# A change to a kernel

A Trainium2 kernel in raw Bass. Each change is traced through the code before it is run; then its result is given, and at the end why.

## The inputs

From the reference program:

~~~python
kernel_name = 'mk_xattn_seq_d1_seqx_r4_0fcf36'
~~~

The reference program's inputs, by name, type and shape:

~~~text
x: float32 [16, 256, 512]
ctx_2048: float32 [16, 256, 512]
L0_xattn_Wq: float32 [256, 256]
L0_xattn_Wk: float32 [256, 256]
L0_xattn_Wv: float32 [256, 256]
L0_xattn_Wo: float32 [256, 256]
L0_xattn_ln_q_g: float32 [256]
L0_xattn_ln_q_b: float32 [256]
L0_xattn_ln_kv_g: float32 [256]
L0_xattn_ln_kv_b: float32 [256]
L0_xattn_ffn_ln_g: float32 [256]
L0_xattn_ffn_ln_b: float32 [256]
L0_xattn_W1: float32 [256, 512]
L0_xattn_b1: float32 [512]
L0_xattn_W2: float32 [512, 256]
L0_xattn_b2: float32 [256]
~~~

## The kernel

This version passes the check below. Parts that the changes do not touch are left out, as marked.

~~~python
from contextlib import ExitStack
import concourse.bass as bass
from concourse import mybir
F32 = mybir.dt.float32
F32R = mybir.dt.float32r
ALU = mybir.AluOpType
ACT = mybir.ActivationFunctionType
AX_X = mybir.AxisListType.X
P = 128
D = 16
HG = 4
EPS = 1e-5
TERMS = 4
REST = TERMS * D
MROW = P - 2
DMA = 16
def xattn_kernel(nc, x, ctx_in, Wq, Wk, Wv, Wo, ln_q_g, ln_q_b, ln_kv_g, ln_kv_b,
                 ffn_g, ffn_b, W1, b1, W2, b2, pos, out):
    B, C, T = x.shape
    H = C // D
    CT = C // P
    KC = T // P
    NG = H // HG
    STEPS = NG * KC
    UNITS = STEPS * HG
    F = W1.shape[1]
    FT = F // P
    LEAD = KC + 2
    STACK = TERMS * DMA
    SCALE = float(D) ** -0.5
    HPT = H // CT
    PAIR = HG // CT
    def head(g, j):
        return j % CT * HPT + g * PAIR + j // CT
    r_dram = nc.dram_tensor("r_scratch", [B, C, T], F32, kind="Internal").ap()
    ctx_dram = nc.dram_tensor("ctx_scratch", [B, H, 2 * D, T], F32, kind="Internal").ap()
    inv_dram = nc.dram_tensor("inv_scratch", [B, H, T], F32, kind="Internal").ap()
    with ExitStack() as es:
        def sb(name, shape, dt=F32):
            return es.enter_context(nc.sbuf_tensor(name, shape, dt))
        def bank(name, shape=(P, 512)):
            return es.enter_context(nc.psum_tensor(name, list(shape), F32))
        def sem(name):
            return es.enter_context(nc.semaphore(name))
# ... lines 45 to 102 left out
        rest_done = {"k": sem("k_ln_lo"), "q": sem("q_ln_lo")}
        proj = {"k": sem("k_proj"), "q": sem("q_proj")}
        hi_done = {"k": sem("k_hi"), "q": sem("q_hi")}
        lo_done = {"k": sem("k_lo"), "q": sem("q_lo")}
        stacked = [sem(f"stacked{g}_{i}") for g in range(NG) for i in range(PAIR)]
        v_made = sem("v_made")
        v_done = sem("v_done")
        mx_made = sem("mx_made")
# ... lines 111 to 132 left out
        def wait_apart(eng, semaphore, value):
            if not isinstance(value, int):
                value = eng.to_reg(value)
            eng.wait_ge(consts, 1)
            eng.wait_ge(semaphore, value)
        def unit_of(b, s, j):
            return b * UNITS + s * HG + j
# ... lines 140 to 172 left out
        def zero(b):
            return isinstance(b, int) and b == 0
        def turns(eng, turn):
            turn(0, 0)
            turn(1, 1)
            with eng.Fori(1, B // 2 - 1) as i:
                turn(2 * i, 0)
                turn(2 * i + 1, 1)
            turn(B - 2, 0)
            turn(B - 1, 1)
        def is_last(b):
            return isinstance(b, int) and b == B - 1
        with nc.Block() as block:
            @block.sync
            def _(sp):
                def load(b, n):
                    if not (isinstance(b, int) and b == 0):
                        wait_apart(sp, tr_in[n], b * 2)
                    d = {"k": ctx_in, "q": x}[n]
                    sp.dma_start(src[n][:, :, :], d[b].rearrange("(t p) n -> p t n", p=P)
                                 ).then_inc(loaded[n], DMA)
                def fill_stack(b, g):
                    wait_apart(sp, lo_done["k"], b * 2 + 2)
                    wait_apart(sp, lo_done["q"], b * 2 + 2)
                    if not (isinstance(b, int) and b == 0):
                        wait_apart(sp, sc_made, unit_of(b, (g + 1) * KC, 0) - UNITS)
                    for i in range(PAIR):
# ... lines 200 to 206 left out
                def store_pv(b, g):
                    wait_apart(sp, pv_out, b * NG + g + 1)
                    sp.dma_start(ctx_dram[b, g * HG:(g + 1) * HG].rearrange("h r n -> (h r) n"),
                                 pv_sb[:, g % 2, :]).then_inc(pv_stored[g], DMA)
                def load_ctx(b):
                    for g in range(NG):
                        wait_apart(sp, pv_stored[g], (b + 1) * DMA)
                    sp.dma_start(sums[:, :], ctx_dram[b, :, D, :].rearrange("h (a n) -> h a n", a=P // H)
                                 ).then_inc(sums_loaded, DMA)
                    if not (isinstance(b, int) and b == 0):
                        wait_apart(sp, wo_made, b * CT)
                    for t in range(CT):
                        sp.dma_start(ctx_raw[:, t, :], ctx_dram[b].rearrange("(h t) r n -> t h r n", t=CT)[t, :, 0:D, :]
                                     ).then_inc(ctx_loaded, DMA)
                def spread_inverse(b):
                    wait_apart(sp, inverted, b + 1)
                    sp.dma_start(inv_dram[b].rearrange("h (a n) -> h a n", a=P // H), sums[:, :]
                                 ).then_inc(inv_stored, DMA)
                    wait_apart(sp, inv_stored, (b + 1) * DMA)
                    for t in range(CT):
                        sp.dma_start(inv_sum[:, t, :], inv_dram[b].rearrange("(h t) n -> t h n", t=CT)[t]
                                     .unsqueeze(1).to_broadcast([HPT, D, T])).then_inc(inv_loaded, DMA)
                def store_r(b):
                    wait_apart(sp, r_done, b * CT + CT)
                    sp.dma_start(r_dram[b].rearrange("(t p) n -> p t n", p=P), r_out[:, :, :]
                                 ).then_inc(r_stored, DMA)
                def save_q(b):
                    wait_apart(sp, ln_done["q"], b * 2 + 2)
                    if not (isinstance(b, int) and b == 0):
                        wait_apart(sp, q_kept, b * DMA)
                    sp.dma_start(q_mid[:, :, :], ln["q"][:, :, :]).then_inc(q_saved, DMA)
                def keep_q(b):
                    wait_apart(sp, q_saved, b * DMA + DMA)
                    if not (isinstance(b, int) and b == 0):
                        wait_apart(sp, r_done, b * CT)
                    sp.dma_start(q_res[:, :, :], q_mid[:, :, :]).then_inc(q_kept, DMA)
                def load_r(b, i):
                    if not (isinstance(b, int) and b < 2):
                        wait_apart(sp, f_tr_in, b * 2 - 2)
                        wait_apart(sp, f_kept, b - 1)
                    if isinstance(b, int) and b == 3:
                        wait_apart(sp, r_stored, B * DMA)
                    sp.dma_start(r_buf[:, i, :, :], r_dram[b].rearrange("(t p) n -> p t n", p=P)
                                 ).then_inc(r_loaded[i], DMA)
                def store(b):
                    wait_apart(sp, out_done, b * CT + CT)
                    sp.dma_start(out[b].rearrange("(t p) n -> p t n", p=P), out_buf[:, :, :]
                                 ).then_inc(out_stored, DMA)
                def batch(b, first=False, last=False, load_more=True):
                    fill_stack(b, NG - 1)
                    if not first:
                        store_pv(b - 1, NG - 1)
                        load_ctx(b - 1)
                    if load_more:
                        load(b + 2, "k")
                        load(b + 2, "q")
                    if not first:
                        spread_inverse(b - 1)
                    store_pv(b, 0)
                    if not last:
                        fill_stack(b + 1, 0)
                    store_pv(b, 1)
                    if not last:
                        fill_stack(b + 1, 1)
                        fill_stack(b + 1, 2)
                    if not first:
                        store_r(b - 1)
                    keep_q(b)
                    if not last:
                        save_q(b + 1)
                    store_pv(b, 2)
# ... lines 278 to 297 left out
                sp.dma_start(b1_col[:, :], b1.rearrange("(t p) -> p t", p=P),
                             allow_slow_non_contiguous=True).then_inc(ffw_weights, DMA)
                batch(B - 1, last=True, load_more=False)
                load_r(2, 0)
                store_pv(B - 1, NG - 1)
# ... lines 303 to 318 left out
            def _(pool):
                def add_pos(b, n):
                    pool.wait_ge(loaded[n], b * DMA + DMA)
                    pool.tensor_tensor(src[n][:, :, :], src[n][:, :, :], pe_tab[:, :, :], ALU.add
                                       ).then_inc(pos_added[n], 1)
                def inv_std(b, n):
                    wait_apart(pool, stat_done[n], b * KC + KC)
                    pool.tensor_scalar(rstd[n][:, :], mv[n][:, :, 1], EPS, None, ALU.add
                                       ).then_inc(rstd_step[n], 1)
                    pool.wait_ge(rstd_step[n], b * 2 + 1)
                    pool.tensor_tensor(rstd[n][:, :], rstd[n][:, :], neg_half[:, :], ALU.pow
                                       ).then_inc(rstd_step[n], 1)
                def normalise(b, n):
                    wait_apart(pool, rstd_step[n], b * 2 + 2)
                    for c in range(KC):
                        pool.tensor_scalar(tok[n][:, c, :], tok[n][:, c, :], mv[n][:, c, 0:1],
                                           rstd[n][:, c:c + 1], ALU.subtract, ALU.mult
                                           ).then_inc(normed[n], 1)
                def ln_rest(b, n, t):
                    wait_apart(pool, rounded[n], b * 2 + t + 1)
                    pool.tensor_tensor(ln_parts[n][:, 1, t, :], ln[n][:, t, :],
                                       ln_parts[n][:, 0, t, :].bitcast(F32), ALU.subtract
                                       ).then_inc(rest_done[n], 1)
                def tokens(b):
                    inv_std(b, "k")
                    normalise(b, "k")
                    inv_std(b, "q")
                pool.memset(ident[:, :], 0.0).then_inc(consts, 1)
# ... lines 347 to 377 left out
                for pair in stacked:
                    pool.wait_ge(pair, B * STACK)
                pool.wait_ge(ffw_weights, 3 * DMA)
                splits = ((w_1[:, :, :], w1_split), (w_2, w2_split))
                for full, split in splits:
                    pool.tensor_copy(split[0], full).then_inc(ffw_split, 1)
                for n, (full, split) in enumerate(splits):
                    pool.wait_ge(ffw_split, n + 1)
                    pool.tensor_tensor(split[1], full, split[0].bitcast(F32), ALU.subtract
                                       ).then_inc(ffw_split, 1)
                pool.wait_ge(q_kept, B * DMA)
                def inv_std_f(b):
                    wait_apart(pool, f_stat, b * KC + KC)
                    if not zero(b):
                        pool.wait_ge(f_normed, b * KC)
                    pool.tensor_scalar(rstd_f[:, :], mv_f[:, :, 1], EPS, None, ALU.add).then_inc(f_rstd, 1)
                    pool.wait_ge(f_rstd, b * 2 + 1)
                    pool.tensor_tensor(rstd_f[:, :], rstd_f[:, :], neg_half[:, :], ALU.pow
                                       ).then_inc(f_rstd, 1)
                def keep_r(b, i):
                    if not (isinstance(b, int) and b < 2):
                        wait_apart(pool, out_done, b * CT - CT)
                    wait_apart(pool, r_loaded[i], (b - i) * (DMA // 2) + DMA)
                    pool.tensor_copy(r_keep[i][:, :, :], r_buf[:, i, :, :]).then_inc(f_kept, 1)
                def turn(b, i):
                    inv_std_f(b)
                    keep_r(b, i)
                turns(pool, turn)
            @block.scalar
            def _(act):
                def take_tok(b, n, half):
                    act.wait_ge(tr_in[n], b * 2 + half + 1)
                    if half == 0 and not (isinstance(b, int) and b == 0):
                        act.wait_ge(tr_out[n], b * 2)
                    act.activation(tok[n][:, 2 * half:2 * half + 2, :], t_ps[half][:, :], ACT.Copy
                                   ).then_inc(tok_ready[n], 1)
                def take_ln(b, n, t):
                    act.wait_ge(tr_out[n], b * 2 + t + 1)
                    if t == 0 and not (isinstance(b, int) and b == 0):
                        act.wait_ge(proj[n], b * 2)
                        act.wait_ge(rest_done[n], b * 2)
                        if n == "k":
                            act.wait_ge(v_made, b * KC)
                        else:
                            act.wait_ge(q_saved, b * DMA)
                    act.activation(ln[n][:, t, :], t_ps[t][:, :], ACT.Identity,
                                   scale=gain[n][:, t:t + 1], bias=bias[n][:, t:t + 1]
                                   ).then_inc(ln_done[n], 1)
                def round_ln(b, n, t):
                    act.wait_ge(ln_done[n], b * 2 + t + 1)
                    act.activation(ln_parts[n][:, 0, t, :], ln[n][:, t, :], ACT.Copy).then_inc(rounded[n], 1)
                def take_hi(b, n, t):
                    act.wait_ge(proj[n], b * 2 + t + 1)
                    if not (isinstance(b, int) and b == 0):
                        if n == "k" and t == 0:
                            for pair in stacked:
                                act.wait_ge(pair, b * STACK)
                    act.activation(hi[n][:, t, :], qk_ps[n][:, :], ACT.Copy).then_inc(hi_done[n], 1)
                def take_v(b, c):
                    act.wait_ge(v_made, b * KC + c + 1)
                    if not (isinstance(b, int) and b == 0):
                        act.wait_ge(pv_made, b * STEPS + c + 1 - KC)
                    act.activation(v_ones[:, c, :, 0:D],
                                   xc_ps[:, 0:C].rearrange("p (h d) -> p h d", d=D), ACT.Copy
                                   ).then_inc(v_done, 1)
                def exp(b, s, j, first=False):
                    act.wait_ge(sc_made, unit_of(b, s, j) + 1)
                    if j == 0 and not (first and s < 2):
                        act.wait_ge(pv_made, b * STEPS + s - 1)
                    act.activation(probs[:, s % 2, j, :], sc_ps[j % 2][:, :], ACT.Exp, scale=SCALE
                                   ).then_inc(exp_done, 1)
                def place_max(b, g):
                    act.wait_ge(mlo_done, b * NG + g + 1)
                    act.dma_start(stacks[MROW:MROW + 2, g, 1, :, :, :].bitcast(F32),
                                 m_both[:, :].bitcast(F32)).then_inc(m_placed[g], DMA)
                def take_pv(b, g, first=False):
                    act.wait_ge(pv_made, b * STEPS + (g + 1) * KC)
                    if g >= 2:
                        act.wait_ge(pv_stored[g - 2], (b + 1) * DMA)
                    elif not first:
                        act.wait_ge(pv_stored[g + 2], b * DMA)
                    act.activation(pv_sb[:, g % 2, :], pv_ps[:, :], ACT.Copy).then_inc(pv_out, 1)
                def take_tok_f(b, half):
                    act.wait_ge(f_tr_in, b * 2 + half + 1)
                    if half == 0 and not zero(b):
                        act.wait_ge(f_tr_out, b * 2)
                    act.activation(tok_f[:, 2 * half:2 * half + 2, :], t_ps[half][:, :], ACT.Copy
                                   ).then_inc(f_tok, 1)
                def take_ln_f(b):
                    for t in range(CT):
                        act.wait_ge(f_tr_out, b * 2 + t + 1)
                        act.activation(h_hi[:, t, :], t_ps[t][:, :], ACT.Identity,
                                       scale=gf[:, t:t + 1], bias=bf[:, t:t + 1]).then_inc(f_ln, 1)
                    if not zero(b):
                        act.wait_ge(h_split, b * CT)
                    for t in range(CT):
                        act.activation(h_full[:, t, :], t_ps[t][:, :], ACT.Identity,
                                       scale=gf[:, t:t + 1], bias=bf[:, t:t + 1]).then_inc(f_ln, 1)
                def gelu(b, i, f):
                    act.wait_ge(up_made, b * FT + f + 1)
                    if f == 0 and not (isinstance(b, int) and b < 2):
                        act.wait_ge(down_made, b * CT - CT)
                    act.activation(act_hi[i][:, f, :], up_ps[f][:, :], ACT.Gelu,
                                   bias=b1_col[:, f:f + 1]).then_inc(gelu_done, 1)
                    if not zero(b):
                        act.wait_ge(act_split, b * FT - FT + f + 1)
                    act.activation(act_full[:, f, :], up_ps[f][:, :], ACT.Gelu,
                                   bias=b1_col[:, f:f + 1]).then_inc(gelu_done, 1)
                def turn(b, i):
                    gelu(b, i, 0)
                    if not is_last(b):
                        take_tok_f(b + 1, 0)
                        take_tok_f(b + 1, 1)
                    gelu(b, i, 1)
                    gelu(b, i, 2)
                    if not is_last(b):
                        take_ln_f(b + 1)
                    gelu(b, i, 3)
                def batch(b, first=False, last=False, more=True):
                    for s in range(STEPS):
                        exp(b, s, 0, first)
                        if last and s == 13:
                            take_tok_f(0, 0)
                            take_tok_f(0, 1)
                        if not last:
                            if s == 2:
                                round_ln(b + 1, "k", 0)
                            if s == 3:
                                take_ln(b + 1, "q", 0)
                            if s in (4, 6):
                                take_hi(b + 1, "k", s // 5)
                            if s in (5, 7):
                                take_hi(b + 1, "q", s // 6)
                            if s == 14:
                                take_v(b + 1, 0)
                        if s in (0, 1) and not first:
                            take_v(b, s + 1)
                        if more and s in (10, 11, 12, 13):
                            take_tok(b + 2, "k" if s < 12 else "q", s % 2)
                        exp(b, s, 1, first)
                        if s % KC == 3 and s + 1 < STEPS:
                            place_max(b, (s + 1) // KC)
                        elif s % KC == 3 and not last:
                            place_max(b + 1, 0)
                        if not last:
                            if s == 1:
                                take_ln(b + 1, "k", 0)
                            if s == 3:
                                take_ln(b + 1, "q", 1)
                            if s == 4:
                                round_ln(b + 1, "q", 1)
                        exp(b, s, 2, first)
                        if s % KC == 0 and s:
                            take_pv(b, s // KC - 1, first)
                        if s == 0 and not first:
                            take_pv(b - 1, NG - 1)
                        if not last:
                            if s == 1:
                                take_ln(b + 1, "k", 1)
                            if s == 2:
                                round_ln(b + 1, "k", 1)
                        exp(b, s, 3, first)
                        if s == 1:
                            take_v(b, 3)
                        if s == 3 and not last:
                            round_ln(b + 1, "q", 0)
                act.dma_start(w_raw["k"], Wk.rearrange("(t p) n -> p t n", p=P)).then_inc(weights, DMA)
                act.dma_start(w_raw["q"], Wq.rearrange("(t p) n -> p t n", p=P)).then_inc(weights, DMA)
                act.dma_start(w_raw["v"], Wv.rearrange("(t p) n -> p t n", p=P)).then_inc(weights, DMA)
                act.dma_start(w_o[:, :, :], Wo.rearrange("(t p) n -> p t n", p=P)).then_inc(weights, DMA)
                for dst, v in ((gq, ln_q_g), (bq, ln_q_b), (gk, ln_kv_g), (bk, ln_kv_b),
                               (gf, ffn_g), (bf, ffn_b), (b2_col, b2)):
                    act.dma_start(dst, v.rearrange("(t p) -> p t", p=P),
                                  allow_slow_non_contiguous=True).then_inc(weights, DMA)
                for n in "kq":
                    for half in range(2):
                        take_tok(0, n, half)
                act.wait_ge(weights, 11 * DMA)
                for n in "kqv":
                    act.activation(w_split[n][:, 0], w_raw[n], ACT.Copy).then_inc(w_hi_done, 1)
                for n in "kq":
                    for t in range(CT):
                        take_ln(0, n, t)
                    for t in range(CT):
                        round_ln(0, n, t)
                for n in "kq":
                    for t in range(CT):
                        take_hi(0, n, t)
                for n in "kq":
                    for half in range(2):
                        take_tok(1, n, half)
                for c in range(3):
                    take_v(0, c)
                place_max(0, 0)
                batch(0, first=True)
                with act.Fori(1, B - 2) as b:
                    batch(b)
                batch(B - 2, more=False)
                batch(B - 1, last=True, more=False)
                take_pv(B - 1, NG - 1)
                act.wait_ge(ffw_weights, 3 * DMA)
                take_ln_f(0)
                turns(act, turn)
            @block.vector
            def _(dve):
                def token_stats(b, n, c):
                    dve.wait_ge(tok_ready[n], b * 2 + c // 2 + 1)
                    dve.bn_stats(stat[n][:, c, :], tok[n][:, c, :]).then_inc(bn_done[n], 1)
                def mean_var(b, n):
                    if not (isinstance(b, int) and b == 0):
                        wait_apart(dve, normed[n], b * KC)
                    wait_apart(dve, bn_done[n], b * KC + KC)
                    for c in range(KC):
                        dve.bn_aggr(mv[n][:, c, :], stat[n][:, c, :]).then_inc(stat_done[n], 1)
                def normalise(b, n, c):
                    dve.wait_ge(rstd_step[n], b * 2 + 2)
                    dve.tensor_scalar(tok[n][:, c, :], tok[n][:, c, :], mv[n][:, c, 0:1],
                                      rstd[n][:, c:c + 1], ALU.subtract, ALU.mult
                                      ).then_inc(normed[n], 1)
                def take_lo(b, n, t):
                    dve.wait_ge(hi_done[n], b * 2 + t + 1)
                    dve.tensor_tensor(lo[n][:, t, :], qk_ps[n][:, :], hi[n][:, t, :].bitcast(F32),
                                      ALU.subtract).then_inc(lo_done[n], 1)
                def row_max(b, q, j, first=False):
                    g, c = q // KC, q % KC
                    dve.wait_ge(mx_made, unit_of(b, q, j) + 1)
                    if c == 0 and j == 0 and not (first and g < 2):
                        dve.wait_ge(mt_made, b * NG + g - 1)
                    dve.tensor_reduce(neg_max[:, g % 2, 0, j * KC + c:j * KC + c + 1], mx_ps[j % 2][:, :],
                                      AX_X, ALU.max, negate=True).then_inc(mx_done, 1)
                def repeat_max(b, g):
                    dve.wait_ge(mx_done, unit_of(b, (g + 1) * KC, 0))
                    dve.tensor_copy(neg_max[:, g % 2, 1, :], neg_max[:, g % 2, 0, :]).then_inc(mx_twice, 1)
                def split_max(b, g, first=False):
                    dve.wait_ge(mt_made, b * NG + g + 1)
                    dve.tensor_copy(m_hi[:, :], xc_ps[0:2 * HG * KC, 0:P]).then_inc(mhi_done, 1)
                    if g >= 1:
                        dve.wait_ge(m_placed[g - 1], b * DMA + DMA)
                    elif not first:
                        dve.wait_ge(m_placed[NG - 1], b * DMA)
                    dve.wait_ge(mhi_done, b * NG + g + 1)
                    dve.scalar_tensor_tensor(m_both[:, :], m_hi[:, :].bitcast(F32), lo_rows[:, 0:1],
                                             xc_ps[0:2 * HG * KC, 0:P], ALU.mult, ALU.add
                                             ).then_inc(mlo_done, 1)
                def invert_sums(b):
                    dve.wait_ge(sums_loaded, b * DMA + DMA)
                    dve.reciprocal(sums[:, :], sums[:, :]).then_inc(inverted, 1)
                def scale_ctx(b, t):
                    dve.wait_ge(ctx_loaded, (b + 1) * 2 * DMA)
                    dve.wait_ge(inv_loaded, (b + 1) * 2 * DMA)
                    dve.tensor_tensor(ctx_raw[:, t, :], ctx_raw[:, t, :], inv_sum[:, t, :], ALU.mult
                                      ).then_inc(ctx_done, 1)
                def add_q(b, t):
                    dve.wait_ge(wo_made, b * CT + t + 1)
                    if t == 0:
                        dve.wait_ge(q_kept, b * DMA + DMA)
                        if not (isinstance(b, int) and b == 0):
                            dve.wait_ge(r_stored, b * DMA)
                    dve.tensor_tensor(r_out[:, t, :], xc_ps[:, :], q_res[:, t, :], ALU.add
                                      ).then_inc(r_done, 1)
                def tokens(b, s, j):
                    if (s, j) in STATS_K:
                        token_stats(b, "k", STATS_K.index((s, j)))
                    if (s, j) in STATS_Q:
                        token_stats(b, "q", STATS_Q.index((s, j)))
                    if (s, j) in ((1, 3), (3, 3)):
                        mean_var(b, "k" if s == 1 else "q")
                    if (s, j) in NORM_Q:
                        normalise(b, "q", NORM_Q.index((s, j)))
                STATS_K = ((0, 1), (0, 3), (1, 1), (1, 3))
                STATS_Q = ((2, 1), (2, 3), (3, 1), (3, 3))
                NORM_Q = ((5, 1), (5, 3))
                def batch(b, first=False, last=False, more=True):
                    for s in range(STEPS):
                        q = s + LEAD
                        nb, nq = (b, q) if q < STEPS else (b + 1, q - STEPS)
                        for j in range(HG):
                            if q < STEPS or not last:
                                row_max(nb, nq, j, first and q < STEPS)
                            if q % KC == KC - 1 and j == HG - 1 and (q < STEPS or not last):
                                repeat_max(nb, nq // KC)
                            if not last:
                                if s == 0 and j in (1, 3):
                                    normalise(b + 1, "q", 2 + j // 2)
                                if s in (4, 6) and j == 1:
                                    take_lo(b + 1, "k", s // 5)
                                if s in (5, 7) and j == 1:
                                    take_lo(b + 1, "q", s // 6)
                            if more:
                                tokens(b + 2, s - 10, j)
                            if not first:
                                if (s, j) == (2, 1):
                                    invert_sums(b - 1)
                                if s in (5, 6) and j == 3:
                                    scale_ctx(b - 1, s - 5)
                                if s in (8, 9) and j == 1:
                                    add_q(b - 1, s - 8)
                            if s % KC == 2 and j == 3:
                                if s + 2 < STEPS:
                                    split_max(b, (s + 2) // KC)
                                elif not last:
                                    split_max(b + 1, 0)
                dve.memset(stacks[REST:P, :, 0].bitcast(F32), 1.0).then_inc(cleared, 1)
                for n in "kq":
                    for c in range(KC):
                        token_stats(0, n, c)
                    mean_var(0, n)
                for n in "kq":
                    for c in range(KC):
                        normalise(0, n, c)
                for i, n in enumerate("kqv"):
                    dve.wait_ge(w_hi_done, i + 1)
                    dve.tensor_tensor(w_split[n][:, 1], w_raw[n], w_split[n][:, 0].bitcast(F32), ALU.subtract
                                      ).then_inc(w_lo_done, 1)
                dve.memset(stacks[REST:P, :, 1].bitcast(F32), 0.0).then_inc(cleared, 1)
                for n in "kq":
                    for t in range(CT):
                        take_lo(0, n, t)
                for q in range(LEAD):
                    for j in range(HG):
                        row_max(0, q, j, True)
                        tokens(1, q, j)
                    if q == KC - 1:
                        repeat_max(0, 0)
# ... lines 702 to 705 left out
                batch(B - 2, more=False)
                batch(B - 1, last=True, more=False)
                def stats_f(b):
                    for c in range(KC):
                        dve.wait_ge(f_tok, b * 2 + c // 2 + 1)
                        dve.bn_stats(stat_f[:, c, :], tok_f[:, c, :]).then_inc(f_bn, 1)
                    for c in range(KC):
                        wait_apart(dve, f_bn, b * KC + c + 1)
                        dve.bn_aggr(mv_f[:, c, :], stat_f[:, c, :]).then_inc(f_stat, 1)
                def normalise_f(b):
                    dve.wait_ge(f_rstd, b * 2 + 2)
                    for c in range(KC):
                        dve.tensor_scalar(tok_f[:, c, :], tok_f[:, c, :], mv_f[:, c, 0:1],
                                          rstd_f[:, c:c + 1], ALU.subtract, ALU.mult
                                          ).then_inc(f_normed, 1)
                def h_rest(b):
                    for t in range(CT):
                        dve.wait_ge(f_ln, b * 2 * CT + CT + t + 1)
                        dve.tensor_tensor(h_lo[:, t, :], h_full[:, t, :], h_hi[:, t, :].bitcast(F32),
                                          ALU.subtract).then_inc(h_split, 1)
                def act_rest(b, i, f):
                    dve.wait_ge(gelu_done, (b * FT + f) * 2 + 2)
                    dve.tensor_tensor(act_lo[i][:, f, :], act_full[:, f, :], act_hi[i][:, f, :].bitcast(F32),
                                      ALU.subtract).then_inc(act_split, 1)
                def finish(b, i, t):
                    dve.wait_ge(down_made, b * CT + t + 1)
                    if t == 0 and not zero(b):
                        dve.wait_ge(out_stored, b * DMA)
                    if t == 0:
                        dve.wait_ge(f_kept, b + 1)
                    dve.scalar_tensor_tensor(out_buf[:, t, :], down_ps[t][:, :], b2_col[:, t:t + 1],
                                             r_keep[i][:, t, :], ALU.add, ALU.add).then_inc(out_done, 1)
                def turn(b, i):
# ... lines 739 to 742 left out
                    if zero(b):
                        invert_sums(B - 1)
                    else:
                        if isinstance(b, int) and b == 1:
                            add_q(B - 1, 0)
                        finish(b - 1, 1 - i, 0)
                    if not is_last(b):
                        normalise_f(b + 1)
                    act_rest(b, i, 2)
                    if isinstance(b, int) and b == 1:
                        add_q(B - 1, 1)
                    if not is_last(b):
                        h_rest(b + 1)
                    if zero(b):
                        scale_ctx(B - 1, 0)
                        scale_ctx(B - 1, 1)
                    else:
                        finish(b - 1, 1 - i, 1)
                    act_rest(b, i, 3)
# ... lines 762 to 768 left out
            def _(pe):
                def transpose_in(b, n, half):
                    if half == 0:
                        pe.wait_ge(pos_added[n], b + 1)
                    if n == "q":
                        pe.wait_ge(tok_ready["k"], b * 2 + half + 1)
                    elif not (isinstance(b, int) and b == 0):
                        pe.wait_ge(lo_done["kq"[half]], b * 2)
                    for c in range(2):
# ... lines 778 to 783 left out
                def transpose_out(b, n, t):
                    if t == 0:
                        pe.wait_ge(normed[n], b * KC + KC)
                    if n == "k":
                        pe.wait_ge(tok_ready["q"], b * 2 + t + 1)
                    else:
                        pe.wait_ge(ln_done["k"], b * 2 + t + 1)
                    for c in range(KC):
                        m = pe.transpose(t_ps[t][:, c * P:(c + 1) * P], tok[n][:, c, t * P:(t + 1) * P],
                                         ident[:, :])
                    m.then_inc(tr_out[n], 1)
                TERMS_3 = ((0, 0), (0, 1), (1, 0))
                def project(b, n, t):
                    if t == 0:
                        pe.wait_ge(rounded[n], b * 2 + 2)
                    if t == 1:
                        pe.wait_ge(lo_done[n], b * 2 + 1)
                    elif n == "k":
                        pe.wait_ge(ln_done["q"], b * 2 + 1)
                    cols = slice(t * P, (t + 1) * P)
                    for k in range(CT):
                        for part in (0, 1):
                            pe.matmul(qk_ps[n][:, :], w_split[n][:, part, k, cols], ln_parts[n][:, 0, k, :],
                                      start=(k + part == 0), stop=False)
                    if t == 0:
                        pe.wait_ge(rest_done[n], b * 2 + 2)
                    for k in range(CT):
                        m = pe.matmul(qk_ps[n][:, :], w_split[n][:, 0, k, cols], ln_parts[n][:, 1, k, :],
                                      start=False, stop=(k == CT - 1))
                    m.then_inc(proj[n], 1)
                def make_v(b, c):
                    if c == 0:
                        pe.wait_ge(ln_done["k"], b * 2 + 2)
                        if not (isinstance(b, int) and b == 0):
                            pe.wait_ge(mlo_done, b * NG)
                    elif c == 1 and not (isinstance(b, int) and b == 0):
                        pe.wait_ge(mlo_done, b * NG + 1)
                    elif c == 3 and isinstance(b, int) and b == 0:
                        pe.wait_ge(mlo_done, 1)
                    else:
                        pe.wait_ge(v_done, b * KC + c)
                    for i, (part, w_part) in enumerate(TERMS_3):
                        for k in range(CT):
                            m = pe.matmul(xc_ps[:, 0:C], ln_parts["k"][:, part, k, c * P:(c + 1) * P],
                                          w_split["v"][:, w_part, k, :],
                                          start=(i + k == 0), stop=(i == 2 and k == CT - 1))
                    m.then_inc(v_made, 1)
                def transpose_max(b, g, first=False, last=False):
                    pe.wait_ge(mx_twice, b * NG + g + 1)
                    if g == 0:
                        pe.wait_ge(v_done, b * KC + (3 if first else 1))
                    elif g == 1:
                        pe.wait_ge(v_done, b * KC + KC)
                    elif g == 3 and not first:
                        pe.wait_ge(r_done, b * CT)
                    else:
                        pe.wait_ge(mlo_done, b * NG + g)
                    pe.transpose(xc_ps[0:2 * HG * KC, 0:P], neg_max[:, g % 2, :, :], ident[:, :]
                                 ).then_inc(mt_made, 1)
                def max_scores(b, q, j, fresh=False):
                    g, c = q // KC, q % KC
                    if c == 0 and j % CT == 0:
                        pe.wait_ge(stacked[PAIR * g + j // CT], b * STACK + STACK)
                    if not (fresh and q == 0 and j < 2):
                        pe.wait_ge(mx_done, unit_of(b, q, j) - 1)
                    k_rows, q_rows = (stacks[0:MROW, g, n, j // CT, j % CT, :] for n in (0, 1))
                    pe.matmul(mx_ps[j % 2][:, :], q_rows[:, c * P:(c + 1) * P], k_rows,
                              start=True, stop=True).then_inc(mx_made, 1)
                def scores(b, s, j, first=False):
                    g, c = s // KC, s % KC
                    if c == 0 and j == 0:
                        pe.wait_ge(m_placed[g], b * DMA + DMA)
                    if not (first and s == 0 and j < 2):
                        pe.wait_ge(exp_done, unit_of(b, s, j) - 1)
                    k_rows, q_rows = (stacks[:, g, n, j // CT, j % CT, :] for n in (0, 1))
                    pe.matmul(sc_ps[j % 2][:, :], k_rows[:, c * P:(c + 1) * P], q_rows,
                              start=True, stop=True).then_inc(sc_made, 1)
# ... lines 861 to 870 left out
                def transpose_in_f(b, i, half):
                    if half == 0:
                        pe.wait_ge(r_loaded[i], (b - i) * (DMA // 2) + DMA)
                        if not zero(b):
                            pe.wait_ge(f_ln, b * 2 * CT)
                    for c in range(2):
                        for t in range(CT):
                            at = c * C + t * P
                            m = pe.transpose(t_ps[half][:, at:at + P],
                                             r_buf[:, i, t, (2 * half + c) * P:(2 * half + c + 1) * P],
                                             ident[:, :])
                    m.then_inc(f_tr_in, 1)
                def transpose_out_f(b, t):
                    if t == 0:
                        pe.wait_ge(f_normed, b * KC + KC)
                        pe.wait_ge(f_tok, b * 2 + 2)
                    for c in range(KC):
                        m = pe.transpose(t_ps[t][:, c * P:(c + 1) * P], tok_f[:, c, t * P:(t + 1) * P],
                                         ident[:, :])
                    m.then_inc(f_tr_out, 1)
# ... lines 891 to 906 left out
                def down(b, i, t):
                    if not zero(b):
                        pe.wait_ge(out_done, b * CT - CT + t + 1)
                    elif t == 0:
                        pe.wait_ge(pv_out, B * NG)
                    else:
                        pe.wait_ge(r_done, B * CT)
                    cols = slice(t * P, (t + 1) * P)
# ... lines 915 to 926 left out
                def turn(b, i):
# ... lines 928 to 931 left out
                    up(b, 1)
                    if isinstance(b, int) and b == 1:
                        out_proj(B - 1, 0, end=True)
                    if not zero(b):
                        down(b - 1, 1 - i, 0)
                    up(b, 2)
                    if isinstance(b, int) and b == 1:
                        out_proj(B - 1, 1, end=True)
                    up(b, 3)
                    if not is_last(b):
                        transpose_out_f(b + 1, 0)
                        transpose_out_f(b + 1, 1)
                    if not zero(b):
                        down(b - 1, 1 - i, 1)
                def out_proj(b, t, end=False):
                    if t == 0:
                        pe.wait_ge(ctx_done, b * CT + CT)
                    if t == 0:
                        pe.wait_ge(mlo_done, b * NG + NG + (0 if end else 3))
                    else:
                        pe.wait_ge(r_done, b * CT + 1)
                    for k in range(CT):
                        m = pe.matmul(xc_ps[:, :], w_o[:, k, t * P:(t + 1) * P], ctx_raw[:, k, :],
                                      start=(k == 0), stop=(k == CT - 1))
                    m.then_inc(wo_made, 1)
                def batch(b, first=False, last=False, more=True):
                    for s in range(STEPS):
                        q = s + LEAD
                        nb, nq = (b, q) if q < STEPS else (b + 1, q - STEPS)
                        todo = q < STEPS or not last
                        for j in (0, 1):
                            scores(b, s, j, first)
                            if todo:
                                max_scores(nb, nq, j)
                        if s:
                            prob_value(b, s - 1, first)
                        elif not first:
                            prob_value(b - 1, STEPS - 1)
                        if s % KC == 2:
                            if s + 2 < STEPS:
                                transpose_max(b, (s + 2) // KC, first)
                            elif not last:
                                transpose_max(b + 1, 0)
                        if s == 1:
                            make_v(b, 3)
                        for j in (2, 3):
                            scores(b, s, j, first)
                            if todo:
                                max_scores(nb, nq, j)
                        if s in (7, 8) and not first:
                            out_proj(b - 1, s - 7)
                        if not last:
                            if s in (0, 2):
                                for t in range(CT):
                                    transpose_out(b + 1, "k" if s == 0 else "q", t)
                            if s in (3, 5):
                                project(b + 1, "k", s // 5)
                            if s in (4, 6):
                                project(b + 1, "q", s // 6)
                            if s == 13:
                                make_v(b + 1, 0)
                        if more and s in (9, 10, 11, 12):
                            transpose_in(b + 2, "k" if s < 11 else "q", (s - 9) % 2)
                        if s == 15 and not last:
                            make_v(b + 1, 1)
                        if s == 0 and not first:
                            make_v(b, 2)
                        if last and s == 12:
                            transpose_in_f(0, 0, 0)
                            transpose_in_f(0, 0, 1)
                pe.wait_ge(consts, 5)
                for n in "kq":
                    for half in range(2):
                        transpose_in(0, n, half)
                for n in "kq":
                    for t in range(CT):
                        transpose_out(0, n, t)
                pe.wait_ge(weights, 11 * DMA)
                pe.wait_ge(w_lo_done, 3)
                for n in "kq":
                    for t in range(CT):
                        project(0, n, t)
                for n in "kq":
                    for half in range(2):
                        transpose_in(1, n, half)
                for c in range(3):
                    make_v(0, c)
                pe.wait_ge(consts, 6)
                pe.wait_ge(cleared, 2)
                for q in range(LEAD):
                    for j in range(HG):
                        max_scores(0, q, j, fresh=True)
                    if q == KC - 1:
                        transpose_max(0, 0, first=True)
                batch(0, first=True)
                with pe.Fori(1, B - 2) as b:
                    batch(b)
                batch(B - 2, more=False)
                batch(B - 1, last=True, more=False)
                prob_value(B - 1, STEPS - 1)
                transpose_out_f(0, 0)
                transpose_out_f(0, 1)
                pe.wait_ge(mx_done, B * UNITS)
                pe.wait_ge(ffw_split, 4)
                turns(pe, turn)
                down(B - 1, 1, 0)
                down(B - 1, 1, 1)
_INS = ['x', 'ctx_2048', 'L0_xattn_Wq', 'L0_xattn_Wk', 'L0_xattn_Wv', 'L0_xattn_Wo', 'L0_xattn_ln_q_g',
        'L0_xattn_ln_q_b', 'L0_xattn_ln_kv_g', 'L0_xattn_ln_kv_b', 'L0_xattn_ffn_ln_g', 'L0_xattn_ffn_ln_b',
        'L0_xattn_W1', 'L0_xattn_b1', 'L0_xattn_W2', 'L0_xattn_b2']
_OUTS = [((16, 256, 512), 'float32')]
def positions(c, t):
    import math
    import numpy as np
    f = np.float32
    div = np.exp((np.arange(0, c, 2, dtype=f) * f(-math.log(10000.0) / c)).astype(np.float64)).astype(f)
    ang = (np.arange(t, dtype=f)[:, None] * div).astype(np.float64)
    pe = np.zeros((t, c), f)
    pe[:, 0::2] = np.sin(ang)
    pe[:, 1::2] = np.cos(ang)
    return np.ascontiguousarray(pe.T)
def kernel(**inputs):
# ... lines 1054 to 1059 left out
    for name in _INS:
        a = _np.ascontiguousarray(inputs[name])
        arrays[f"in_{name}_dram"] = a
        args.append(nc.dram_tensor(f"in_{name}_dram", a.shape, _mybir.dt.from_np(a.dtype), kind="ExternalInput").ap())
    table = positions(inputs["x"].shape[1], inputs["x"].shape[2])
    arrays["in_positions_dram"] = table
    args.append(nc.dram_tensor("in_positions_dram", table.shape, _mybir.dt.from_np(table.dtype), kind="ExternalInput").ap())
    for i, (shape, dtype) in enumerate(_OUTS):
        dt = _mybir.dt.from_np(_np.dtype(dtype))
        args.append(nc.dram_tensor(f"out_{i}_dram", shape, dt, kind="ExternalOutput").ap())
# ... lines 1070 to 1073 left out
~~~

## The check

Each version is built for the chip and then run in the instruction-level simulator with its race detector on. The run must end, and the outputs must be finite and agree with the reference within bounds. A version can fail by a data race, a semaphore race, a deadlock, NaN or inf, wrong values, a read of memory that it has not written, or a refusal by the build. The simulator fills memory that was never written with NaN and refuses most reads of bytes that still belong to an earlier tile. The race detector takes semaphore waits and drains, with what follows from them, as order. Queue order serves between TensorE's matmuls and transposes, except in the row-tile case below; on another engine it does not order a compute instruction's write after an earlier compute instruction's read, whatever the distance. It also counts as data races, when nothing orders them, two engines on one PSUM bank and 32-partition quadrant, reads included; two matmuls from different row tiles of one tiling mode into one bank and quadrant; and two Pool instructions in which different Q7 cores both read or both write the same 16 partitions, the cores being counted from each operand's start partition. A wait on an engine's compute instruction covers its earlier compute instructions. Most reads of SBUF or PSUM bytes last written under another tensor's name are refused, padding included.

## Change 1, to the kernel above

~~~diff
--- before.py
+++ after.py
@@ -500,18 +500,20 @@
                             take_tok_f(0, 0)
                             take_tok_f(0, 1)
                         if not last:
-                            if s == 2:
-                                round_ln(b + 1, "k", 0)
                             if s == 3:
                                 take_ln(b + 1, "q", 0)
-                            if s in (4, 6):
-                                take_hi(b + 1, "k", s // 5)
+                            if s == 4:
+                                round_ln(b + 1, "q", 1)
+                            if s == 6:
+                                take_hi(b + 1, "k", 1)
                             if s in (5, 7):
                                 take_hi(b + 1, "q", s // 6)
                             if s == 14:
                                 take_v(b + 1, 0)
                         if s in (0, 1) and not first:
                             take_v(b, s + 1)
+                        if s == 2:
+                            take_v(b, 3)
                         if more and s in (10, 11, 12, 13):
                             take_tok(b + 2, "k" if s < 12 else "q", s % 2)
                         exp(b, s, 1, first)
@@ -521,26 +523,26 @@
                             place_max(b + 1, 0)
                         if not last:
                             if s == 1:
-                                take_ln(b + 1, "k", 0)
+                                take_ln(b + 1, "k", 1)
+                            if s == 2:
+                                round_ln(b + 1, "k", 0)
                             if s == 3:
                                 take_ln(b + 1, "q", 1)
                             if s == 4:
-                                round_ln(b + 1, "q", 1)
+                                take_hi(b + 1, "k", 0)
                         exp(b, s, 2, first)
                         if s % KC == 0 and s:
                             take_pv(b, s // KC - 1, first)
                         if s == 0 and not first:
                             take_pv(b - 1, NG - 1)
+                        exp(b, s, 3, first)
                         if not last:
-                            if s == 1:
-                                take_ln(b + 1, "k", 1)
+                            if s == 0:
+                                take_ln(b + 1, "k", 0)
                             if s == 2:
                                 round_ln(b + 1, "k", 1)
-                        exp(b, s, 3, first)
-                        if s == 1:
-                            take_v(b, 3)
-                        if s == 3 and not last:
-                            round_ln(b + 1, "q", 0)
+                            if s == 3:
+                                round_ln(b + 1, "q", 0)
                 act.dma_start(w_raw["k"], Wk.rearrange("(t p) n -> p t n", p=P)).then_inc(weights, DMA)
                 act.dma_start(w_raw["q"], Wq.rearrange("(t p) n -> p t n", p=P)).then_inc(weights, DMA)
                 act.dma_start(w_raw["v"], Wv.rearrange("(t p) n -> p t n", p=P)).then_inc(weights, DMA)
@@ -640,13 +642,10 @@
                         token_stats(b, "k", STATS_K.index((s, j)))
                     if (s, j) in STATS_Q:
                         token_stats(b, "q", STATS_Q.index((s, j)))
-                    if (s, j) in ((1, 3), (3, 3)):
-                        mean_var(b, "k" if s == 1 else "q")
-                    if (s, j) in NORM_Q:
-                        normalise(b, "q", NORM_Q.index((s, j)))
-                STATS_K = ((0, 1), (0, 3), (1, 1), (1, 3))
-                STATS_Q = ((2, 1), (2, 3), (3, 1), (3, 3))
-                NORM_Q = ((5, 1), (5, 3))
+                    if (s, j) in ((2, 3), (5, 3)):
+                        mean_var(b, "k" if s == 2 else "q")
+                STATS_K = ((0, 1), (1, 1), (1, 3), (2, 1))
+                STATS_Q = ((3, 1), (3, 3), (4, 1), (5, 1))
                 def batch(b, first=False, last=False, more=True):
                     for s in range(STEPS):
                         q = s + LEAD
@@ -657,9 +656,9 @@
                             if q % KC == KC - 1 and j == HG - 1 and (q < STEPS or not last):
                                 repeat_max(nb, nq // KC)
                             if not last:
-                                if s == 0 and j in (1, 3):
-                                    normalise(b + 1, "q", 2 + j // 2)
-                                if s in (4, 6) and j == 1:
+                                if s < 2 and j in (1, 3):
+                                    normalise(b + 1, "q", 2 * s + j // 2)
+                                if (s, j) in ((4, 3), (6, 1)):
                                     take_lo(b + 1, "k", s // 5)
                                 if s in (5, 7) and j == 1:
                                     take_lo(b + 1, "q", s // 6)
@@ -972,8 +971,9 @@
                                 transpose_max(b, (s + 2) // KC, first)
                             elif not last:
                                 transpose_max(b + 1, 0)
-                        if s == 1:
-                            make_v(b, 3)
+                        if s == 0 and not last:
+                            for t in range(CT):
+                                transpose_out(b + 1, "k", t)
                         for j in (2, 3):
                             scores(b, s, j, first)
                             if todo:
@@ -981,9 +981,9 @@
                         if s in (7, 8) and not first:
                             out_proj(b - 1, s - 7)
                         if not last:
-                            if s in (0, 2):
+                            if s == 2:
                                 for t in range(CT):
-                                    transpose_out(b + 1, "k" if s == 0 else "q", t)
+                                    transpose_out(b + 1, "q", t)
                             if s in (3, 5):
                                 project(b + 1, "k", s // 5)
                             if s in (4, 6):
@@ -996,6 +996,8 @@
                             make_v(b + 1, 1)
                         if s == 0 and not first:
                             make_v(b, 2)
+                        if s == 1:
+                            make_v(b, 3)
                         if last and s == 12:
                             transpose_in_f(0, 0, 0)
                             transpose_in_f(0, 0, 1)
~~~

### Trace

**Step 1. The hunks.**
- ACT `batch`, first part: `round_ln(b+1,"k",0)` leaves the slot before `exp(b,2,1)`. `round_ln(b+1,"q",1)` enters at s=4 and `take_hi(b+1,"k",0)` leaves that slot. `take_v(b,3)` enters at s=2 after `exp(b,2,0)`. Touches `ln_parts`, `hi`, `v_ones`, `xc_ps`; `rounded`, `hi_done`, `v_done`.
- ACT `batch`, second part: `take_ln(b+1,"k",1)` goes to s=1 after exp 1, `round_ln` k 0 to s=2 after exp 1, `take_hi` k 0 to s=4 after exp 1.
- ACT `batch`, third part: `take_ln(b+1,"k",0)` goes from s=1 (after exp 1) to the end of s=0 (after exp 3). `take_v(b,3)` leaves the end of s=1.
- DVE `tokens`: new `STATS_K`, `STATS_Q`; `mean_var` k at (2,3), q at (5,3); `NORM_Q` removed. Touches `stat`, `mv`, `bn_done`, `stat_done`.
- DVE `batch`: `normalise(b+1,"q",0..3)` at s=0 and 1; `take_lo` k 0 at (4,3).
- PE `batch`: `transpose_out(b+1,"k",t)` moves to before scores 2 and 3 of s=0; `make_v(b,3)` moves from before scores 2 and 3 of s=1 to the end of s=1.

Sizes, from the output shape (16, 256, 512): CT=2, KC=4, H=16, NG=4, STEPS=16, UNITS=64, LEAD=6.

**Step 2. First ACT part: rounding order and `take_hi`.** Is the order of `rounded` still t 0 then t 1? For k: s=2 after exp 1, then s=2 after exp 3. For q: end of s=3, then s=4 after exp 0. Each opens with `act.wait_ge(ln_done[n], b * 2 + t + 1)`. `project(b+1,"q",0)` at the end of PE step 4 needs `rounded["q"]` at +2, and ACT gives it after exp(4,0), whose scores PE has issued by then. `take_hi` k 0 after exp(4,1) needs `proj["k"]`, issued at the end of PE step 3. The counts agree.

**Step 3. `take_v(b,3)` at s=2.** Who needs it? `transpose_max(b,1)` in PE step 2 has `pe.wait_ge(v_done, b * KC + KC)`. ACT needs exp(2,0) first, and scores(2,0) stands before `transpose_max` on PE; `exp` also wants `pv_made` at b*16+1, from `prob_value(b,0)` in PE step 1. Taken alone, this pair makes no circle. The waits inside `prob_value` are left out.

**Step 4. `take_ln(b+1,"k",0)` at the end of s=0.** Its waits, with the argument b+1:
- `act.wait_ge(tr_out[n], b * 2 + t + 1)`: `transpose_out(b+1,"k",0)` now stands in PE step 0 before scores(0,2). It waits for `normed["k"]` and `tok_ready["q"]`, which come from Pool and from ACT's earlier work.
- `act.wait_ge(proj[n], b * 2)` and `rest_done`: met by the preceding projections.
- for k, `act.wait_ge(v_made, b * KC)`: with b+1 this is (b+1)*4.

Each `make_v` adds one to `v_made`, four per batch, so (b+1)*4 requires `make_v(b,3)`. This wait protects `ln_parts["k"]`, which `make_v` reads and the next rounding overwrites, and `ln["k"]` ahead of it.

**Step 5. Where is `make_v(b,3)` on PE now?** At the end of s=1, after scores(1,2) and scores(1,3). Can PE reach it while ACT stands at the end of s=0? Run batch 0, `first=True`, by hand.

Before the batch PE has issued `make_v(0,0)`, `(0,1)`, `(0,2)`, so `v_made` reaches 3. In ACT step 0 there is no `take_v` or `take_pv` under `first`, so it runs exp(0,0) to exp(0,3) and `exp_done` becomes 4. Then comes `take_ln(1,"k",0)`: t is 0 and its argument is 1, so the guarded waits are emitted, and ACT waits for `v_made` >= 4 with the value at 3.

PE step 1: `scores` waits for `exp_done` >= `unit_of(b, s, j) - 1`. For (1,0) that is 3, met. For (1,1) it is 4, met. For (1,2) it is 5, and `exp_done` stands at 4. The fifth increment is exp(1,0), which follows the blocked `take_ln` on ACT. PE therefore cannot pass scores(1,2), and `make_v(0,3)` is behind it.

**Step 6. Does anything else break the circle?** The only printed increment of `v_made` is in `make_v`, and the only printed increment of `exp_done` is in `exp`. Could ACT start exp(1,0) around the blocked activation? The Trainium skill's PSUM page states that ScalarE's queue is strict FIFO, and its TensorE page lets only LDWEIGHTS be pulled ahead, while MATMULs stay in program order. Neither engine can overtake. The unseen `prob_value` body could only add another place for PE to stop.

Before the change, `take_ln(b+1,"k",0)` followed exp(1,1), while `make_v(b,3)` preceded scores(1,2); that needed only exps already issued. The two moves crossed the pair in opposite directions.

**Step 7. A middle batch, for instance b=5.** `take_ln(6,"k",0)` waits for `v_made` >= 24, hence `make_v(5,3)`. That one has `pe.wait_ge(v_done, b * KC + c)` = 23, supplied by `take_v(5,2)`, which ACT runs in s=1 after the blocked instruction. So there is a second circle, independent of the scores. In the last batch, b=15, `if not last` removes `take_ln`, so none forms there; batch 0 is never finished anyway.

**Step 8. DVE hunks.** Are all four q chunks normalised once? Index `2 * s + j // 2` gives 0,1 at s=0 and 2,3 at s=1. In the prologue `tokens(1, q, j)` runs q=0..5, so (5,3) gives `mean_var(1,"q")` before `normalise(1,"q",0)`. Stats chunks 0 to 3 precede their `mean_var` in both lists. For rewriting `mv`, `wait_apart(dve, normed[n], b * KC)` covers the reads by the later normalisations. `transpose_out(b+1,"q",0)` at the end of PE step 2 needs the fourth normalise, at DVE (1,3), reachable from the max scores of PE step 1. Pool's batch lines are left out, so its position around the later q statistics stays undecided.

**Step 9. `take_lo` k 0 at (4,3).** `hi_done` comes from ACT step 4; `project(b+1,"k",1)` at the end of PE step 5 waits for `lo_done`. The order of k 0, q 0, k 1, q 1 is kept.

**Step 10. Weighing.** The circle of steps 4 and 5 is met on every schedule: ACT at `v_made` >= 4, PE at `exp_done` >= 5, in the first batch. No race or wrong value in the printed lines needs to be reached before it. The forecast is that this version hangs in step 0 to 1 of batch 0.

Verdict before the run: it deadlocks (chance of passing: 2 in 100).

### Result

The version deadlocked.

~~~text
DeadlockException: Deadlock detected!
simulate(): machine quiescent with 38 timeline(s) still parked — deadlock:
  core 0 I-121: parked on SemWait { wait: SyncWait { sync_type: semaphore, id: 161, ant_name: Some("pv_out"), wait_mode: sem_ge_imm, wait_value: Some(1), wait_reg: None }, receive_overhead_ns: 0 }
  core 0 I-2407: parked on SemWait { wait: SyncWait { sync_type: semaphore, id: 148, ant_name: Some("mx_made"), wait_mode: sem_ge_imm, wait_value: Some(31), wait_reg: None }, receive_overhead_ns: 7 }
  core 0 I-3925: parked on SemWait { wait: SyncWait { sync_type: semaphore, id: 159, ant_name: Some("exp_done"), wait_mode: sem_ge_imm, wait_value: Some(5), wait_reg: None }, receive_overhead_ns: 29 }
[cut]
~~~

## Trying a fix

Step 5 found it: the `exp_done` wait for 5 is `scores(0,1,2)`, behind which `make_v(0,3)` stands; `mx_made` 31 is `row_max(0,7,2)`. The early `take_ln` must follow `exp(b,1,1)` and `take_v(b,2)`, which also cures step 7; ACT's own line is cut.

~~~diff
--- before.py
+++ after.py
@@ -524,4 +524,5 @@
                         if not last:
                             if s == 1:
+                                take_ln(b + 1, "k", 0)
                                 take_ln(b + 1, "k", 1)
                             if s == 2:
@@ -538,6 +539,4 @@
                         exp(b, s, 3, first)
                         if not last:
-                            if s == 0:
-                                take_ln(b + 1, "k", 0)
                             if s == 2:
                                 round_ln(b + 1, "k", 1)
~~~

With `exp(b,1,1)` issued, `exp_done` lets `scores(b,1,3)` go, and `take_v(b,2)` supplies the `v_done` count, so PE reaches `make_v(b,3)` while ACT waits. `take_ln` for k 0 still precedes k 1 and both roundings. The later `make_v`, the early transposes and the moved statistics stay as changed. The remaining risk is Pool's left-out batch order around the q statistics and the body of `prob_value`; the printed waits appear to cover both. Chance of passing: 88 in 100.

The patched version passed the check.

The run confirms that the circle is gone and that neither Pool's left-out order nor the left-out body of `prob_value` blocks the patched version, which the printed waits alone could not show; the patched version was not run on a chip. It cures the fault and gives up the k 0 `take_ln` slot in step 0. "must follow `exp(b,1,1)`" holds only while `take_ln` keeps the `v_made` wait: what `make_v` reads is `ln_parts`, first overwritten by `round_ln`, which could carry that wait instead.

## Why change 1 failed

The rule is in the code: an in-order engine must not wait for an increment that depends on its own later instruction. Before the change, `take_ln(b + 1, "k", 0)` stood after `take_v(b, 2)` and exp(b,1,1), so all that `make_v(b, 3)` needed from ACT was already ahead of it.

A chip would hang too (not run): the PSUM page of the Trainium skill gives ScalarE a strict FIFO queue and keeps MATMULs in program order.

The trace in hindsight. The forecast was right, and step 5 decided it.

Step 4 is false in part: the wait protects "`ln["k"]` ahead of it". In the printed lines `make_v` reads `ln_parts["k"]` and `w_split`, not `ln`; the readers of `ln["k"]` are `round_ln` and `ln_rest`, covered by `rest_done`, since `ln_rest` waits for `rounded`.

Step 7's second circle recounts correctly (24, and 23 from `take_v(5,2)`), but no run reached it. It needs only the move of `take_ln` on ACT, not that of `make_v(b, 3)` on PE. Step 8's doubt about Pool's left-out batch lines is not settled by the hang; the patched version keeps those statistics slots and passes.

To carry over. When an instruction with a wait moves earlier on one engine, or the producer of its increment moves later on another, count the semaphores at the new places and check what the producer's engine must pass first. Check also which buffer the wait guards, since it may belong on a later instruction.
